# A change to a kernel

A Trainium2 kernel in raw Bass. Each change is traced through the code before it is run; then its result is given, and at the end why.

## The inputs

The reference program's inputs, by name, type and shape:

~~~text
x: float32 [16, 256, 512]
ctx_2048: float32 [16, 256, 512]
L0_attn_Wq: float32 [512, 512]
L0_attn_bq: float32 [512]
L0_attn_Wk: float32 [512, 512]
L0_attn_bk: float32 [512]
L0_attn_Wv: float32 [512, 512]
L0_attn_bv: float32 [512]
L0_attn_Wo: float32 [512, 512]
L0_attn_bo: float32 [512]
L0_attn_slopes: float32 [16]
L0_xattn_ssm_kernel: float32 [32, 512]
L0_xattn_D: float32 [32]
L0_ffn_router_gate: float32 [8, 512]
L0_ffn_expert_gate_up: float32 [8, 512, 512]
L0_ffn_expert_down: float32 [8, 256, 512]
~~~

## The kernel

This version passes the check below. Parts that the changes do not touch are left out, as marked.

~~~python
from contextlib import ExitStack
import concourse.bass as bass
from concourse import mybir
F32 = mybir.dt.float32
F32R = mybir.dt.float32r
BF16 = mybir.dt.bfloat16
I32 = mybir.dt.int32
U32 = mybir.dt.uint32
ALU = mybir.AluOpType
ACT = mybir.ActivationFunctionType
AX_X = mybir.AxisListType.X
P = 128
# ... lines 13 to 17 left out
def wait_apart(engine, semaphore, value, passed):
    engine.wait_ge(semaphore, value)
    engine.sem_inc(passed, 1)
def reciprocal_sqrt(pool, out, variance, var_eps, scratch, step, count, done, passed):
    pool.tensor_scalar(var_eps, variance, EPS, None, ALU.add).then_inc(step, 1)
    wait_apart(pool, step, count + 1, passed)
    pool.tensor_scalar(out.bitcast(I32), var_eps.bitcast(I32), -0.5, RSQRT_MAGIC, ALU.mult, ALU.add).then_inc(step, 1)
    n = 2
    for i in range(NEWTON_STEPS):
        wait_apart(pool, step, count + n, passed)
        pool.tensor_tensor(scratch, var_eps, out, ALU.mult).then_inc(step, 1)
        wait_apart(pool, step, count + (n + 1), passed)
        pool.tensor_tensor(scratch, scratch, out, ALU.mult).then_inc(step, 1)
        wait_apart(pool, step, count + (n + 2), passed)
        pool.tensor_scalar(scratch, scratch, -0.5, 1.5, ALU.mult, ALU.add).then_inc(step, 1)
        wait_apart(pool, step, count + (n + 3), passed)
        last = pool.tensor_tensor(out, out, scratch, ALU.mult)
        n += 4
        if i < NEWTON_STEPS - 1:
            last.then_inc(step, 1)
    last.then_inc(done, 1)
def build_decoder(nc, x, ctx_t, wq_t, bq, wk_t, bk, wv_t, bv, wo_t, bo, slopes,
                  ssm_kernel, ssm_d, router_t, gate_up, down, out):
    B, T, E = x.shape
    H = slopes.shape[0]
    DH = E // H
    TT = T // P
    EC = E // P
    NT = B * TT
    HPC = P // DH
    Q_SCALE = DH ** -0.5
    SH = ssm_kernel.shape[0]
    SD = T // SH
    NE = router_t.shape[1]
    FI = down.shape[1]
    assert TT == 2 and EC == 4 and HPC == 4 and H == 16 and SD == 8 and B % 2 == 0
    x_tiles = x.rearrange("b (t p) e -> p (b t) e", p=P)
    out_tiles = out.rearrange("b (t p) e -> p (b t) e", p=P)
    with ExitStack() as whole:
        def sem(name):
            return whole.enter_context(nc.semaphore(name))
        def sbuf(name, shape, dt=F32, scope=whole):
            return scope.enter_context(nc.sbuf_tensor(name, shape, dt))
        def psum(name, shape, scope):
            return scope.enter_context(nc.psum_tensor(name, shape, F32))
        passed = sem("passed")
        ident = sbuf("ident", [P, P])
        all_stats = sbuf("all_stats", [P, NT, 6])
        all_moments = sbuf("all_moments", [P, NT, 2])
        all_rstd = sbuf("all_rstd", [P, NT])
        var_eps = sbuf("var_eps", [P, NT])
# ... lines 69 to 76 stand in the diff
            x_res = sbuf("x_res", [P, NT, E], scope=later)
            ctx_g = sbuf("ctx_g", [P, EC, GB * T], scope=later)
        x1_load = [sem(f"x1_load{g}") for g in range(2)]
        ctx_load = sem("ctx_load")
        x1_rstd = sem("x1_rstd")
        ctx_view = ctx_t.rearrange("(m p) n -> p m n", p=P)
        x1_rows = nc.dram_tensor("x1_rows", [B * T, E], F32)
        x1_tiles = x1_rows.rearrange("(n p) e -> p n e", p=P)
        kernel_pad = nc.dram_tensor("kernel_pad", [SH, P + E], F32)
        N_TOK = B * T
        TOP = 2
        N_TILES = TOP * N_TOK // P + NE
        TOKEN, BACK, SCORE, PAIR_ROW = 0, 1, 2, 4
        NO_ROW = 1.0e6
        TABLE_ROWS = NE * N_TOK + NE * P
        row_table = nc.dram_tensor("row_table", [TABLE_ROWS, PAIR_ROW], F32)
        xn_rows = nc.dram_tensor("xn_rows", [N_TOK, E], F32)
        with ExitStack() as scope:
            def sb(name, shape, dt=F32):
                return sbuf(name, shape, dt, scope)
            WEIGHT_BUFS = 2
            wq, wk, wv = [[sb(f"{name}_{part}", [P, EC, E], F32R) for part in ("hi", "lo")]
                          for name in ("wq", "wk", "wv")]
            xn_t = [sb(f"xn_t_{part}", [P, EC, T], F32R) for part in ("hi", "lo")]
            w_in = [sb(f"w_in{i}", [P, 2, E]) for i in range(WEIGHT_BUFS)]
            q_hi, q_lo, k_hi, k_lo = [sb(name, [P, EC, T], F32R) for name in ("q_hi", "q_lo", "k_hi", "k_lo")]
            x_in = [sb(f"x_in{i}", [P, TT, E]) for i in range(2)]
            xn = sb("xn", [P, TT, E])
            free_rows = sb("free_rows", [P, TABLE_ROWS // P, PAIR_ROW])
            x1_stats_of = sb("x1_stats_of", [P, TT, 6])
            x1_moments_of = sb("x1_moments_of", [P, TT, 2])
            stats = sb("stats", [P, TT, 6])
            moments = sb("moments", [P, TT, 2])
            rstd = sb("rstd", [P, TT])
            x_mid = [sb(f"x_mid{i}", [P, TT, E]) for i in range(2)]
            wo = [sb(f"wo_{part}", [P, EC, E], F32R) for part in ("hi", "lo")]
            bq_col = sb("bq_col", [P, EC])
            bk_col = sb("bk_col", [P, EC])
            bv_row = sb("bv_row", [P, E])
            bo_row = sb("bo_row", [P, E])
            slope_row = sb("slope_row", [P, H])
            slope_scaled = sb("slope_scaled", [P, H])
            dist_i = sb("dist_i", [P, T + P], I32)
            dist = sb("dist", [P, T + P])
            dist_neg = sb("dist_neg", [P, T + P])
            alibi = [sb(f"alibi{i}", [P, T + P]) for i in range(2)]
# ... lines 123 to 253 left out
            def _(pool):
                pool.memset(ident[:], 0.0).then_inc(consts, 1)
                pool.wait_ge(consts, 1)
                pool.affine_select(out=ident[:], in_=ident[:], compare_op=ALU.not_equal, fill=1.0, base=0,
# ... lines 258 to 307 left out
            def _(pe):
                def x_transposes(k, par, bank_read, read):
                    b = batch(k, par)
                    pe.wait_ge(xn_ready, b * TT + TT)
                    for half in range(2):
                        if bank_read is not None:
                            pe.wait_ge(bank_read, read + half)
                        for c in range(2):
                            for tt in range(TT):
                                e = 2 * half + c
                                last = pe.transpose(ps_proj[:, half, c * T + tt * P:c * T + tt * P + P],
                                                    xn[:, tt, e * P:e * P + P], ident[:])
# ... lines 320 to 348 left out
                def o_transposes(k, par, v_read):
                    pe.wait_ge(o_kept, batch(k, par) * TT + TT)
                    for half in range(2):
                        if v_read is not None:
                            pe.wait_ge(v_kept, v_read + half)
                        for c in range(2):
                            for tt in range(TT):
                                e = 2 * half + c
                                last = pe.transpose(ps_proj[:, half, c * T + tt * P:c * T + tt * P + P],
                                                    o_norm[:, tt, e * P:e * P + P], ident[:])
# ... lines 359 to 376 left out
                def probs_transposes(k, par, h):
# ... lines 378 to 380 left out
                    for jt in range(TT):
                        for tt in range(TT):
                            last = pe.transpose(ps_probs_t[h % 2][:, jt, tt * P:tt * P + P],
                                                probs[h % 2][:, tt, jt * P:jt * P + P], ident[:])
# ... lines 385 to 446 left out
            def _(dve):
# ... lines 448 to 455 left out
                def normalise(k, par, tt):
                    dve.wait_ge(rstd_ready, batch(k, par) + 1)
                    dve.tensor_scalar(xn[:, tt, :], x_in[par][:, tt, :], moments[:, tt, 0:1], rstd[:, tt:tt + 1],
                                      ALU.subtract, ALU.mult).then_inc(xn_ready, 1)
                def keep_t_lo(k, par, to, kept):
                    for half in range(2):
                        dve.wait_ge(kept, batch(k, par) * 4 + (2 * half + 1))
                        dve.tensor_tensor(to[1][:, 2 * half:2 * half + 2, :],
                                          ps_proj[:, half, :].rearrange("p (c t) -> p c t", t=T),
                                          to[0][:, 2 * half:2 * half + 2, :], ALU.subtract).then_inc(kept, 1)
                def keep_q_lo(k, par, half):
                    n = batch(k, par) * (2 * EC) + half * 4
                    for c in range(2):
                        f = 2 * half + c
                        dve.wait_ge(q_kept, n + (2 + c))
                        dve.scalar_tensor_tensor(q_lo[:, f, :], ps_proj[:, half, c * T:c * T + T], bq_col[:, f:f + 1],
                                                 q_hi[:, f, :], ALU.add, ALU.subtract).then_inc(q_kept, 1)
                def keep_k_lo(k, par, half):
                    n = batch(k, par) * (2 * EC) + half * 4
                    for c in range(2):
                        f = 2 * half + c
                        dve.wait_ge(k_kept, n + (2 + c))
                        dve.scalar_tensor_tensor(k_lo[:, f, :], ps_proj[:, half, c * T:c * T + T], bk_col[:, f:f + 1],
                                                 k_hi[:, f, :], ALU.add, ALU.subtract).then_inc(k_kept, 1)
# ... lines 480 to 573 left out
                def split_lo(n):
                    w, half = halves[n]
                    dve.wait_ge(w_hi_ready, n + 1)
                    dve.tensor_tensor(w[1][:, 2 * half:2 * half + 2, :], w_in[n % WEIGHT_BUFS][:],
                                      w[0][:, 2 * half:2 * half + 2, :], ALU.subtract).then_inc(w_ready, 1)
# ... lines 579 to 619 left out
            def _(act):
                def keep_t_hi(k, par, to, done, kept):
                    for half in range(2):
# ... lines 623 to 625 left out
                        act.activation(to[0][:, 2 * half:2 * half + 2, :], ps_proj[:, half, :], ACT.Copy)\
# ... lines 627 to 659 left out
                def keep_probs_t(k, par, h):
# ... lines 661 to 664 left out
                    act.activation(probs_t[h % 2][:], ps_probs_t[h % 2][:], ACT.Copy).then_inc(probs_t_kept[h % 2], 1)
# ... lines 666 to 692 left out
                def split_hi(n):
                    w, half = halves[n]
                    act.wait_ge(w_load[n % WEIGHT_BUFS], n // WEIGHT_BUFS * 16 + 16)
                    act.activation(w[0][:, 2 * half:2 * half + 2, :], w_in[n % WEIGHT_BUFS][:], ACT.Copy)\
# ... lines 697 to 717 left out
        TAP_BUFS = 4
# ... lines 719 to 724 left out
        with ExitStack() as scope:
            def sb(name, shape, dt=F32):
                return sbuf(name, shape, dt, scope)
# ... lines 728 to 752 left out
            Y_START, PRODS_START, XT_START, X2_START = TAP_BUFS, 2, 2, 8
# ... lines 754 to 762 left out
            def _(sp):
                for g in range(2):
# ... lines 765 to 767 left out
                    with sp.Fori(0, SH // TAP_BUFS) as k:
                        for r in range(TAP_BUFS):
                            sp.wait_ge(y_ready, k * TAP_BUFS + (g * SH + r + 1 - TAP_BUFS + Y_START))
# ... lines 771 to 773 left out
            def _(pool):
                def form_pairs(g, k, par):
                    pool.wait_ge(y_ready, k * 2 + (g * SH + par + 1 - 2 + Y_START))
# ... lines 777 to 802 left out
            def _(pe):
                pe.sem_inc(y_ready, Y_START)
                pe.sem_inc(c_xt_done, XT_DONE_START)
                def x_transposes(g, k, par):
# ... lines 807 to 809 left out
                    for c in range(EC):
                        for tt in range(TT):
                            last = pe.transpose(ps_y[par][:, c, tt * P:tt * P + P], xn_g[par][:, tt, c * P:c * P + P],
                                                ident[:])
# ... lines 814 to 826 left out
                for g in range(2):
# ... lines 828 to 837 left out
                    for t in range(GT):
                        bank = ps_y[t % 8 // EC][:, t % EC, :]
                        pe.wait_ge(x2_ready, g * GT + t + 1 - 8 + X2_START)
                        for c in range(EC):
                            last = pe.transpose(bank[:, c * P:c * P + P], q_g[:, c, t * P:t * P + P], ident[:])
                        last.then_inc(zt_done, 1)
            @block.scalar
            def _(act):
                act.sem_inc(c_xt_kept, XT_START)
                for g in range(2):
                    with act.Fori(0, GB // 2) as k:
                        for par in range(2):
# ... lines 850 to 853 left out
                            act.activation(q_g[:, :, ds(k * (2 * T) + par * T, T)], ps_y[par][:, :, 0:T], ACT.Copy)\
# ... lines 855 to 858 left out
            def _(dve):
                dve.sem_inc(prods_ready, PRODS_START)
                dve.sem_inc(x2_ready, X2_START)
                dve.sem_inc(z_ready, Z_START)
                def row(tile, t):
                    return tile[:, ds(t, 1), :].rearrange("p o e -> p (o e)")
                def normalise(g, k, par):
                    n = k * 2 + (par + g * GB)
                    dve.wait_ge(c_xt_done, n + (1 - 2 + XT_DONE_START))
                    for tt in range(TT):
                        t = n * TT + tt
                        dve.tensor_scalar(xn_g[par][:, tt, :], row(x_res, t), all_moments[:, ds(t, 1), 0], all_rstd[:, ds(t, 1)],
                                          ALU.subtract, ALU.mult).then_inc(c_xn, 1)
                def multiply(g, k, par):
                    h, own = k * 2 + (par + g * SH), k * 2 + par
                    dve.wait_ge(y_ready, h + (1 + Y_START))
# ... lines 875 to 926 left out
        BUFS = 4
        AHEAD = 3
        FC = FI // P
        ROUTE_OPS = 24
        assert NE == 8 and N_TILES % RING == 0 and N_BATCHES % 2 == 0 and ROUNDS >= 2 and RING == 2 * BUFS
        with ExitStack() as scope:
            def sb(name, shape, dt=F32):
                return sbuf(name, shape, dt, scope)
            w_gu_lo = sb("w_gu_lo", [P, NE, EC, 2 * FI], F32R)
# ... lines 936 to 940 left out
            def sb_in(part, name, shape, dt=F32):
                return sbuf(name, shape, dt, part)
            with ExitStack() as routing:
                xn_c = [sb_in(routing, f"xn_c{i}", [P, E]) for i in range(2 * BATCH)]
                w_half = [sb_in(routing, f"w_half{i}", [P, 2, 2 * FI]) for i in range(2)]
# ... lines 946 to 978 left out
                tile_start = sb_in(routing, "tile_start", [P, N_TILES])
            with ExitStack() as tiling:
                pair_row = [sb_in(tiling, f"pair_row{i}", [P, PAIR_ROW]) for i in range(RING)]
                take = [sb_in(tiling, f"take{i}", [P, 1], U32) for i in range(RING)]
                back = [sb_in(tiling, f"back{i}", [P, 1], U32) for i in range(RING)]
                srow = [sb_in(tiling, f"srow{i}", [P, E]) for i in range(BUFS)]
                st = [[sb_in(tiling, f"st_{part}{i}", [P, EC, P], F32R) for part in ("hi", "lo")] for i in range(2)]
                silu_g = [sb_in(tiling, f"silu_g{i}", [P, FI]) for i in range(2)]
                hidden = [sb_in(tiling, f"hidden{i}", [P, FI]) for i in range(2)]
                hidden_t = [sb_in(tiling, f"hidden_t{i}", [P, FC, P]) for i in range(2)]
                y_row = [sb_in(tiling, f"y_row{i}", [P, E]) for i in range(BUFS)]
            ps_x = psum("ps_x", [P, 2, E], scope)
            ps_gu = psum("ps_gu", [P, 2, 2 * FI], scope)
            ps_ht = psum("ps_ht", [P, E], scope)
            ps_down = psum("ps_down", [P, 2, E], scope)
            ps_count = psum("ps_count", [P, E], scope)
            ps_logit = [ps_gu[:, i, :] for i in range(2)]
            ps_rank = ps_ht
            router_load = sem("router_load")
            w_load = sem("w_load")
            w_half_load = [sem(f"w_half_load{i}") for i in range(2)]
            w_gu_hi_ready = sem("w_gu_hi_ready")
            w_gu_ready = [sem(f"w_gu_ready{i}") for i in range(2)]
            m_consts = sem("m_consts")
            m_rstd_step = sem("m_rstd_step")
            m_rstd = sem("m_rstd")
            m_stats = sem("m_stats")
            m_moments = sem("m_moments")
            n_ready = sem("n_ready")
            n_stored = [sem(f"n_stored{i}") for i in range(2 * BATCH)]
            nt_done = sem("nt_done")
            nt_kept = sem("nt_kept")
            logits_done = sem("logits_done")
            logits_read = sem("logits_read")
            const_step = sem("const_step")
            route = sem("route")
            gap_ready = sem("gap_ready")
            ratio_ready = sem("ratio_ready")
            chosen_ready = sem("chosen_ready")
            ranked = sem("ranked")
            pair_rows_ready = sem("pair_rows_ready")
            pairs_scattered = [sem(f"pairs_scattered{i}") for i in range(2)]
            summed = sem("summed")
            counted = sem("counted")
            list_step = sem("list_step")
            tiles_known = sem("tiles_known")
            pair_load = [sem(f"pair_load{i}") for i in range(RING)]
            take_ready = sem("take_ready")
            row_load = [sem(f"row_load{i}") for i in range(BUFS)]
            st_done = sem("st_done")
            st_kept = sem("st_kept")
            gu_done = sem("gu_done")
            silu_ready = sem("silu_ready")
            hidden_ready = sem("hidden_ready")
            ht_done = sem("ht_done")
            ht_kept = sem("ht_kept")
            down_done = sem("down_done")
            y_ready = sem("y_row_ready")
            y_scattered = [sem(f"y_scattered{i}") for i in range(BUFS)]
            x2_stored = sem("x2_stored")
            NT_START, HIDDEN_START, DOWN_START, Y_START, KEPT_START = 2, 2, 2, 2, 1
            xn_view = xn_rows.rearrange("(t p) e -> p t e", p=P)
            out_rows = out.rearrange("b t e -> (b t) e")
            X2_STORES = NE
            assert NT == NE * BATCH and 2 * FI == E
            def row(tile, t):
                return tile[:, ds(t, 1), :].rearrange("p o e -> p (o e)")
            def first_round(k):
                return isinstance(k, int) and k == 0
            def rounds(eng, n, per_round, emit):
                for k in (0, None, n - 1):
                    if k is None and n == 2:
                        pass
                    elif k is None:
                        with eng.Fori(1, n - 1) as k:
                            for r in range(per_round):
                                emit(k, r, False)
                    else:
                        for r in range(per_round):
                            emit(k, r, k == n - 1)
            def route_steps(eng, emit):
                rounds(eng, ROUNDS, 2, lambda k, par, last: emit(k, par, last and par == 1))
            def batch_after(k, par):
                return (k, 1) if par == 0 else (k + 1, 0)
            def batch_before(k, par):
                return (k, 0) if par == 1 else (k - 1, 1)
            def batch_no(k, par):
                return k * 2 + par
            def tile_steps(eng, emit):
                rounds(eng, N_TILES // RING, RING, emit)
            def at(kk, r, ahead=0):
                return (kk + 1, r + ahead - RING) if r + ahead >= RING else (kk, r + ahead)
            def exists(last, r, ahead):
                return not (last and r + ahead >= RING)
            def tile_no(kk, r):
                return kk * RING + r
            def split_lo(eng, half, e):
                lo, hi = [w[:, ds(e, 1), 2 * half:2 * half + 2, :].rearrange("p o c f -> p (o c) f")
                          for w in (w_gu_lo, w_gu_hi)]
                eng.tensor_tensor(lo, w_half[half][:], hi, ALU.subtract).then_inc(w_gu_ready[half], 1)
            def turn(kk, r):
                return kk * (RING // BUFS) + r // BUFS
            block = scope.enter_context(nc.Block())
            @block.sync
            def _(sp):
                sp.dma_start(w_router[:], router_t.rearrange("(c p) n -> p c n", p=P)).then_inc(router_load, 16)
                for e in range(NE):
                    sp.wait_ge(n_ready, e * (NT // NE) + 1)
                    if e:
                        sp.wait_ge(x2_stored, e * 16)
                    tiles = slice(e * (NT // X2_STORES), (e + 1) * (NT // X2_STORES))
                    sp.dma_start(out_tiles[:, tiles, :], x_res[:, tiles, :]).then_inc(x2_stored, 16)
                    sp.dma_start(w_down[:, e, :, :], down[e].rearrange("(c p) n -> p c n", p=P)).then_inc(w_load, 16)
# ... lines 1092 to 1101 left out
                def load_pairs(kk, r, last):
                    n = tile_no(kk, r)
                    if not first_round(kk):
                        wait_apart(sp, y_ready, n + 1 - RING + Y_START, passed)
# ... lines 1106 to 1109 left out
                for i in range(BUFS):
                    sp.wait_ge(y_scattered[i], N_TILES // BUFS * 16)
            @block.gpsimd
            def _(pool):
# ... lines 1114 to 1140 left out
                def route_step(k, par, last):
                    if not (first_round(k) and par == 0):
# ... lines 1143 to 1149 left out
                def gather(kk, r):
                    n = tile_no(kk, r)
                    wait_apart(pool, take_ready, n + 1, passed)
                    if not (first_round(kk) and r < BUFS):
                        wait_apart(pool, st_done, n + 1 - BUFS, passed)
                    pool.indirect_dma_start(
                        out=srow[r % BUFS][:], out_offset=None, in_=xn_rows[:, :],
                        in_offset=bass.IndirectOffsetOnAxis(ap=take[r][:, 0:1], axis=0), bounds_check=N_TOK - 1,
                        oob_is_err=False).then_inc(row_load[r % BUFS], 16)
                def tile_step(kk, r, last):
                    if exists(last, r, AHEAD):
                        gather(*at(kk, r, AHEAD))
                    wait_apart(pool, y_ready, tile_no(kk, r) + 1 + Y_START, passed)
                    if not (first_round(kk) and r == 0):
                        wait_apart(pool, y_scattered[(r - 1) % BUFS], turn(kk, r - 1) * 16 + 16, passed)
                    pool.indirect_dma_start(
                        out=out_rows, out_offset=bass.IndirectOffsetOnAxis(ap=back[r][:, 0:1], axis=0),
                        in_=y_row[r % BUFS][:], in_offset=None, bounds_check=N_TOK - 1,
                        oob_is_err=False, compute_op=ALU.add).then_inc(y_scattered[r % BUFS], 16)
# ... lines 1169 to 1174 left out
            @block.tensor
            def _(pe):
                pe.sem_inc(down_done, DOWN_START)
                def n_transposes(k, par, i):
                    t = batch_no(k, par) * BATCH + i
                    pe.wait_ge(n_ready, t + 1)
                    pe.wait_ge(nt_kept, t + 1 - 2 + NT_START)
                    for c in range(EC):
                        last = pe.transpose(ps_x[:, i % 2, c * P:c * P + P], xn_c[par * BATCH + i][:, c * P:c * P + P],
                                            ident[:])
                    last.then_inc(nt_done, 1)
                def logits(k, par, i):
                    t = batch_no(k, par) * BATCH + i
                    pe.wait_ge(nt_kept, t + 1 + NT_START)
                    if i == 0 and not first_round(k):
                        pe.wait_ge(logits_read, batch_no(k, par) - 1)
                    for c in range(EC):
                        last = pe.matmul(ps_logit[par][:, i * NE:i * NE + NE], xt_c[i % 2][:, c, :], w_router[:, c, :],
                                         start=(c == 0), stop=(c == EC - 1))
                    if i == BATCH - 1:
                        last.then_inc(logits_done, 1)
                def rank(k, par):
                    pe.wait_ge(chosen_ready, batch_no(k, par) + 1)
                    cols = BATCH * NE
                    pe.matmul(ps_rank[:, 0:cols], before_b[:], chosen_b[:, :, :], start=True, stop=False)
                    for d in range(1, BATCH):
                        pe.matmul(ps_rank[:, d * NE:cols], ones_b[:], chosen_b[:, 0:BATCH - d, :], start=False, stop=False)
                    pe.matmul(ps_rank[:, 0:cols], ones_b[:], lane_sum_b[:].unsqueeze(1).to_broadcast([P, BATCH, NE]),
                              start=False, stop=True).then_inc(ranked, 1)
                def route_step(k, par, last):
                    for i in range(BATCH):
                        if i + 1 < BATCH:
                            n_transposes(k, par, i + 1)
                        elif not last:
                            n_transposes(*batch_after(k, par), 0)
                        logits(k, par, i)
                        if i == 1 and not (first_round(k) and par == 0):
                            rank(*batch_before(k, par))
                    if last:
                        rank(k, par)
                pe.wait_ge(router_load, 16)
                pe.wait_ge(m_consts, 14)
                n_transposes(0, 0, 0)
                route_steps(pe, route_step)
                pe.wait_ge(summed, N_BATCHES)
                pe.matmul(ps_count[:, 0:NE], ones_b[:], lane_sum_b[:], start=True, stop=True).then_inc(counted, 1)
# ... lines 1221 to 1229 stand in the diff
                def gate_and_up(kk, r, e):
                    n = tile_no(kk, r)
                    pe.wait_ge(st_kept, n * 2 + 2 + KEPT_START)
                    pe.wait_ge(hidden_ready, n + 1 - 2 + HIDDEN_START)
                    for c in range(EC):
                        for x_part, w_part in ((0, 0), (0, 1), (1, 0)):
                            last = pe.matmul(ps_gu[:, r % 2, :], st[r % 2][x_part][:, c, :],
                                             w_gu[w_part][:, ds(e, 1), c, :].rearrange("p o f -> p (o f)"),
                                             start=(c == 0 and w_part == x_part == 0), stop=(c == EC - 1 and x_part == 1))
                    last.then_inc(gu_done, 1)
                def h_transposes(kk, r):
                    n = tile_no(kk, r)
                    pe.wait_ge(hidden_ready, n + 1 + HIDDEN_START)
                    pe.wait_ge(ht_kept, n + KEPT_START)
                    for c in range(FC):
                        last = pe.transpose(ps_ht[:, c * P:c * P + P], hidden[r % 2][:, c * P:c * P + P], ident[:])
                    last.then_inc(ht_done, 1)
                def down_rows(kk, r, e):
                    n = tile_no(kk, r)
                    pe.wait_ge(ht_kept, n + 1 + KEPT_START)
                    pe.wait_ge(y_ready, n + 1 - 2 + Y_START)
                    for c in range(FC):
                        last = pe.matmul(ps_down[:, r % 2, :], hidden_t[r % 2][:, c, :],
                                         w_down[:, ds(e, 1), c, :].rearrange("p o f -> p (o f)"),
                                         start=(c == 0), stop=(c == FC - 1))
                    last.then_inc(down_done, 1)
                def tile_step(kk, r, last):
                    e = expert(kk, r)
                    if exists(last, r, 1):
                        e_next = expert(*at(kk, r, 1))
                    if exists(last, r, 2):
                        s_transposes(*at(kk, r, 2))
                    h_transposes(kk, r)
                    if exists(last, r, 1):
                        gate_and_up(*at(kk, r, 1), e_next)
                    down_rows(kk, r, e)
                pe.wait_ge(w_load, 16 * NE)
                for half in range(2):
                    pe.wait_ge(w_gu_ready[half], NE)
                pe.wait_ge(tiles_known, 1)
                s_transposes(0, 0)
                s_transposes(0, 1)
                gate_and_up(0, 0, expert(0, 0))
                tile_steps(pe, tile_step)
            @block.scalar
            def _(act):
                act.sem_inc(nt_kept, NT_START)
                act.sem_inc(y_ready, Y_START)
                act.sem_inc(st_kept, KEPT_START)
                def split_hi(e):
                    act.wait_ge(x2_stored, e * 16 + 16)
                    for half in range(2):
                        act.wait_ge(w_half_load[half], e * 16 + 16)
                        act.activation(w_gu_hi[:, ds(e, 1), 2 * half:2 * half + 2, :].rearrange("p o c f -> p (o c) f"),
                                       w_half[half][:], ACT.Copy).then_inc(w_gu_hi_ready, 1)
                def score_ratio(k, par):
                    act.wait_ge(gap_ready, batch_no(k, par) + 1)
                    act.activation(ratio[par][:], ratio[par][:], ACT.Exp).then_inc(ratio_ready, 1)
                def route_step(k, par, last):
                    for i in range(BATCH):
                        t = batch_no(k, par) * BATCH + i
                        buf = par * BATCH + i
                        act.wait_ge(n_ready, t + 1)
                        if not first_round(k):
                            act.wait_ge(n_stored[buf], k * 16)
                        act.dma_start(xn_view[:, ds(t, 1), :], xn_c[buf][:].unsqueeze(1)).then_inc(n_stored[buf], 16)
                        act.wait_ge(nt_done, t + 1)
                        act.activation(xt_c[i % 2][:], ps_x[:, i % 2, :], ACT.Copy).then_inc(nt_kept, 1)
                        if i == 1 and not (first_round(k) and par == 0):
                            score_ratio(*batch_before(k, par))
                    if not first_round(k):
                        split_hi(batch_no(k - 1, par))
                    if last:
                        score_ratio(k, par)
                        split_hi(NE - 2)
                        split_hi(NE - 1)
# ... lines 1306 to 1312 stand in the diff
                    act.wait_ge(hidden_ready, n + 1 - 2 + HIDDEN_START)
                    act.activation(silu_g[r % 2][:], ps_gu[:, r % 2, 0:FI], ACT.Silu).then_inc(silu_ready, 1)
                def weigh(kk, r):
                    n = tile_no(kk, r)
                    act.wait_ge(down_done, n + 1 + DOWN_START)
                    if not (first_round(kk) and r < BUFS):
                        act.wait_ge(y_scattered[r % BUFS], turn(kk, r) * 16)
                    act.activation(y_row[r % BUFS][:], ps_down[:, r % 2, :], ACT.Copy,
                                   scale=pair_row[r][:, SCORE:SCORE + 1]).then_inc(y_ready, 1)
                def tile_step(kk, r, last):
                    if exists(last, r, 2):
                        keep_st(*at(kk, r, 2))
                    if exists(last, r, 1):
                        silu_of(*at(kk, r, 1))
                    weigh(kk, r)
                keep_st(0, 0)
                keep_st(0, 1)
                silu_of(0, 0)
                tile_steps(act, tile_step)
            @block.vector
            def _(dve):
                dve.sem_inc(hidden_ready, HIDDEN_START)
                dve.sem_inc(ht_kept, KEPT_START)
                def n_rows(k, par):
                    for i in range(BATCH):
                        t = batch_no(k, par) * BATCH + i
                        buf = par * BATCH + i
                        if not first_round(k):
                            dve.wait_ge(nt_done, t + 1 - 2 * BATCH)
                            dve.wait_ge(n_stored[buf], k * 16)
                        dve.tensor_scalar(xn_c[buf][:], row(x_res, t), all_moments[:, ds(t, 1), 0], all_rstd[:, ds(t, 1)],
                                          ALU.subtract, ALU.mult).then_inc(n_ready, 1)
                def route_batch(k, par):
                    b = batch_no(k, par)
                    steps = [0]
                    def chain(instruction):
                        steps[0] += 1
                        instruction.then_inc(route, 1)
                        wait_apart(dve, route, b * ROUTE_OPS + steps[0], passed)
                    def by_token(tile):
                        return tile[:].unsqueeze(2).to_broadcast([P, BATCH, NE])
                    logit = ps_logit[par][:, 0:BATCH * NE].rearrange("p (t n) -> p t n", n=NE)
                    numbers = backward[:].unsqueeze(1).to_broadcast([P, BATCH, NE])
                    wait_apart(dve, logits_done, b + 1, passed)
                    for s, values in enumerate((logit, rest[:])):
                        chain(dve.tensor_reduce(best[s][:], values, AX_X, ALU.max))
                        chain(dve.tensor_tensor(is_best[:], values, by_token(best[s]), ALU.is_equal))
                        chain(dve.tensor_tensor(is_best[:], is_best[:], numbers, ALU.mult))
                        chain(dve.tensor_reduce(which[:], is_best[:], AX_X, ALU.max))
                        chain(dve.tensor_tensor(one_hot[:, :, s, :], numbers, by_token(which), ALU.is_equal))
                        if s == 0:
                            chain(dve.scalar_tensor_tensor(rest[:], one_hot[:, :, 0, :], -3.0e38, logit, ALU.mult, ALU.add))
                            dve.sem_inc(logits_read, 1)
                    dve.tensor_tensor(chosen_b[:], one_hot[:, :, 0, :], one_hot[:, :, 1, :], ALU.add).then_inc(chosen_ready, 1)
                    dve.tensor_tensor(ratio[par][:], best[1][:], best[0][:], ALU.subtract).then_inc(gap_ready, 1)
                    if not first_round(k):
                        wait_apart(dve, pairs_scattered[par], k * (BATCH * TOP * 16), passed)
                    def run(instruction):
                        steps[0] += 1
                        instruction.then_inc(route, 1)
                        return steps[0]
                    def need(operation):
                        wait_apart(dve, route, b * ROUTE_OPS + operation, passed)
                    run(dve.tensor_copy(pair_rows[par][:, :, :, 0:2], pair[:, ds(b * BATCH, BATCH), :, :]))
                    wait_apart(dve, ratio_ready, b + 1, passed)
                    added = run(dve.tensor_scalar(ratio_sum[:], ratio[par][:], 1.0, None, ALU.add))
                    wait_apart(dve, ranked, b + 1, passed)
                    placed = run(dve.tensor_tensor(place[:], ps_rank[:, 0:BATCH * NE].rearrange("p (t n) -> p t n", n=NE),
                                                   first_row[:].unsqueeze(1).to_broadcast([P, BATCH, NE]), ALU.add))
                    need(added)
                    first_score = run(dve.reciprocal(pair_rows[par][:, :, 0, SCORE], ratio_sum[:]))
                    need(placed)
                    for s in range(TOP):
# ... lines 1386 to 1397 left out
                    dve.sem_inc(pair_rows_ready, 1)
                    need(in_all)
                    need(run(dve.tensor_copy(lane_sum_b[:], lane_sum[:])))
                    dve.sem_inc(summed, 1)
                    assert steps[0] <= ROUTE_OPS
                    dve.sem_inc(route, ROUTE_OPS - steps[0])
                def route_step(k, par, last):
# ... lines 1405 to 1407 left out
                    if not (first_round(k) and par == 0):
# ... lines 1409 to 1418 left out
                        dve.bn_aggr(all_moments[:, t - 1, :], all_stats[:, t - 1, :]).then_inc(m_moments, 1)
                dve.wait_ge(m_consts, 14)
                for n, (to, of) in enumerate(((backward, backward_i), (first_row, first_row_i), (pair, pair_i),
                                              (tile_iota, tile_iota_i))):
                    dve.tensor_copy(to[:], of[:]).then_inc(const_step, 1)
                dve.wait_ge(const_step, 4)
                dve.wait_ge(m_rstd, 1)
                rounds(dve, ROUNDS, 2, route_step)
                step = [0]
                def chain(instruction):
                    step[0] += 1
                    instruction.then_inc(list_step, 1)
                    dve.wait_ge(list_step, step[0])
                dve.wait_ge(counted, 1)
                chain(dve.tensor_scalar(tiles_i[:], ps_count[:, 0:NE], float(P - 1), None, ALU.add))
                chain(dve.tensor_scalar(tiles_i[:], tiles_i[:], 7, None, ALU.arith_shift_right))
                chain(dve.tensor_copy(tiles_f[:], tiles_i[:]))
                chain(dve.tensor_tensor_scan(tile_end[:], ones_f[:], tiles_f[:], 0.0, ALU.mult, ALU.add))
                chain(dve.tensor_tensor(tile_past[:], tile_iota[:].unsqueeze(2).to_broadcast([P, N_TILES, NE]),
                                        tile_end[:].unsqueeze(1).to_broadcast([P, N_TILES, NE]), ALU.is_ge))
                chain(dve.tensor_reduce(tile_expert[:], tile_past[:], AX_X, ALU.add))
                chain(dve.tensor_tensor(tile_past[:], tile_past[:], tiles_f[:].unsqueeze(1).to_broadcast([P, N_TILES, NE]),
                                        ALU.mult))
                chain(dve.tensor_reduce(tile_start[:], tile_past[:], AX_X, ALU.add))
                chain(dve.tensor_tensor(tile_iota[:], tile_iota[:], tile_start[:], ALU.subtract))
                chain(dve.tensor_scalar(tile_iota[:], tile_iota[:], float(P), None, ALU.mult))
                chain(dve.scalar_tensor_tensor(tile_start[:], tile_expert[:], float(N_TOK), tile_iota[:], ALU.mult, ALU.add))
                chain(dve.tensor_copy(tile_row_i[:], tile_start[:]))
                chain(dve.tensor_scalar(tile_expert[:], tile_expert[:], float(NE - 1), None, ALU.min))
                dve.tensor_copy(tile_expert_i[:], tile_expert[:]).then_inc(tiles_known, 1)
                dve.wait_ge(w_gu_hi_ready, 2 * NE - 1)
                split_lo(dve, 0, NE - 1)
                def read_pairs(kk, r):
                    n = tile_no(kk, r)
                    dve.wait_ge(pair_load[r], kk * 16 + 16)
                    if not first_round(kk):
                        dve.wait_ge(y_scattered[r % BUFS], turn(kk, r) * 16 - 16)
                    dve.tensor_copy(take[r][:], pair_row[r][:, TOKEN:TOKEN + 1])
                    dve.tensor_copy(back[r][:], pair_row[r][:, BACK:BACK + 1]).then_inc(take_ready, 1)
                def keep_ht(kk, r):
                    n = tile_no(kk, r)
                    dve.wait_ge(ht_done, n + 1)
                    dve.wait_ge(down_done, n + 1 - 2 + DOWN_START)
                    dve.tensor_copy(hidden_t[r % 2][:].rearrange("p c t -> p (c t)"), ps_ht[:, 0:FI]).then_inc(ht_kept, 1)
                def gated(kk, r):
                    dve.wait_ge(silu_ready, tile_no(kk, r) + 1)
                    dve.tensor_tensor(hidden[r % 2][:], ps_gu[:, r % 2, FI:2 * FI], silu_g[r % 2][:], ALU.mult)\
# ... lines 1466 to 1472 stand in the diff
                        keep_st_lo(*at(kk, r, 2))
                    keep_ht(kk, r)
                    if exists(last, r, AHEAD + 1):
                        read_pairs(*at(kk, r, AHEAD + 1))
                    if exists(last, r, 1):
                        gated(*at(kk, r, 1))
                for r in range(AHEAD + 1):
                    read_pairs(0, r)
                keep_st_lo(0, 0)
                keep_st_lo(0, 1)
                gated(0, 0)
                tile_steps(dve, tile_step)
def kernel(x, ctx_2048, L0_attn_Wq, L0_attn_bq, L0_attn_Wk, L0_attn_bk, L0_attn_Wv, L0_attn_bv,
           L0_attn_Wo, L0_attn_bo, L0_attn_slopes, L0_xattn_ssm_kernel, L0_xattn_D,
           L0_ffn_router_gate, L0_ffn_expert_gate_up, L0_ffn_expert_down):
    import numpy as np
    import concourse.bacc as bacc
    from concourse.bass_utils import run_bass_kernel_spmd
    B, T, E = x.shape
    n_experts, _, two_f = L0_ffn_expert_gate_up.shape
    laid_out = {
        "x": x,
        "ctx_t": np.transpose(ctx_2048, (2, 0, 1)).reshape(E // P, P, B * T)[:, ::-1].reshape(E, B * T),
        "wq_t": np.transpose(L0_attn_Wq), "bq": np.transpose(np.reshape(L0_attn_bq, (E // P, P))),
        "wk_t": np.transpose(L0_attn_Wk), "bk": np.transpose(np.reshape(L0_attn_bk, (E // P, P))),
        "wv_t": np.transpose(L0_attn_Wv), "bv": L0_attn_bv,
        "wo_t": np.transpose(L0_attn_Wo), "bo": L0_attn_bo,
        "slopes": L0_attn_slopes,
        "ssm_kernel": L0_xattn_ssm_kernel, "ssm_d": L0_xattn_D,
        "router_t": np.transpose(L0_ffn_router_gate),
        "gate_up": np.transpose(np.reshape(L0_ffn_expert_gate_up, (n_experts, E, two_f // 2, 2)), (0, 1, 3, 2)),
        "down": L0_ffn_expert_down,
    }
    nc = bacc.Bacc("TRN2", target_bir_lowering=False, num_devices=1)
    arrays, args = {}, []
    for name, a in laid_out.items():
        a = np.ascontiguousarray(a)
        arrays[f"in_{name}"] = a
        args.append(nc.dram_tensor(f"in_{name}", a.shape, mybir.dt.from_np(a.dtype), kind="ExternalInput").ap())
    args.append(nc.dram_tensor("out", (B, T, E), F32, kind="ExternalOutput").ap())
    build_decoder(nc, *args)
    r = run_bass_kernel_spmd(nc, [arrays], core_ids=[0])
    return r.results[0]["out"]
~~~

## The check

Each version is built for the chip and then run in the instruction-level simulator with its race detector on. The run must end, and the outputs must be finite and agree with the reference within bounds. A version can fail by a data race, a semaphore race, a deadlock, NaN or inf, wrong values, a read of memory that it has not written, or a refusal by the build. The simulator fills memory that was never written with NaN and refuses most reads of bytes that still belong to an earlier tile. The race detector takes semaphore waits and drains, with what follows from them, as order. Queue order serves between TensorE's matmuls and transposes, except in the row-tile case below; on another engine it does not order a compute instruction's write after an earlier compute instruction's read, whatever the distance. It also counts as data races, when nothing orders them, two engines on one PSUM bank and 32-partition quadrant, reads included; two matmuls from different row tiles of one tiling mode into one bank and quadrant; and two Pool instructions in which different Q7 cores both read or both write the same 16 partitions, the cores being counted from each operand's start partition. A wait on an engine's compute instruction covers its earlier compute instructions. Most reads of SBUF or PSUM bytes last written under another tensor's name are refused, padding included.

## Change 1, to the kernel above

~~~diff
--- before.py
+++ after.py
@@ -69,8 +69,6 @@
         newton = sbuf("newton", [P, NT])
         GB = B // 2
         GT = GB * TT
-        NE = router_t.shape[1]
-        FI = down.shape[1]
         with ExitStack() as last_of_all:
             w_gu_hi = sbuf("w_gu_hi", [P, NE, EC, 2 * FI], F32R, scope=last_of_all)
         with ExitStack() as later:
@@ -1221,9 +1219,10 @@
                 def s_transposes(kk, r):
                     n = tile_no(kk, r)
                     pe.wait_ge(row_load[r % BUFS], turn(kk, r) * 16 + 16)
-                    pe.wait_ge(st_kept, n * 2 + KEPT_START)
+                    if not (first_round(kk) and r == 0):
+                        pe.wait_ge(st_kept, n * 2 - 2 + KEPT_START)
                     for c in range(EC):
-                        last = pe.transpose(ps_x[:, 0, c * P:c * P + P], srow[r % BUFS][:, c * P:c * P + P], ident[:])
+                        last = pe.transpose(ps_x[:, r % 2, c * P:c * P + P], srow[r % BUFS][:, c * P:c * P + P], ident[:])
                     last.then_inc(st_done, 1)
                 def expert(kk, r):
                     return pe.value_load(tile_expert_i[0:1, ds(tile_no(kk, r), 1)], min_val=0, max_val=NE - 1)
@@ -1306,7 +1305,7 @@
                 route_steps(act, route_step)
                 def keep_st(kk, r):
                     act.wait_ge(st_done, tile_no(kk, r) + 1)
-                    act.activation(st[r % 2][0][:], ps_x[:, 0, :], ACT.Copy).then_inc(st_kept, 1)
+                    act.activation(st[r % 2][0][:], ps_x[:, r % 2, :], ACT.Copy).then_inc(st_kept, 1)
                 def silu_of(kk, r):
                     n = tile_no(kk, r)
                     act.wait_ge(gu_done, n + 1)
@@ -1466,7 +1465,7 @@
                        .then_inc(hidden_ready, 1)
                 def keep_st_lo(kk, r):
                     dve.wait_ge(st_kept, tile_no(kk, r) * 2 + 1 + KEPT_START)
-                    dve.tensor_tensor(st[r % 2][1][:].rearrange("p c t -> p (c t)"), ps_x[:, 0, :],
+                    dve.tensor_tensor(st[r % 2][1][:].rearrange("p c t -> p (c t)"), ps_x[:, r % 2, :],
                                       st[r % 2][0][:].rearrange("p c t -> p (c t)"), ALU.subtract).then_inc(st_kept, 1)
                 def tile_step(kk, r, last):
                     if exists(last, r, 2):
~~~

### Trace

1. Hunks in order.
   - Hunk 1 drops the second `NE = router_t.shape[1]` and `FI = down.shape[1]`.
   - Hunk 2 moves the PE transposes of `s_transposes` from `ps_x[:, 0]` to `ps_x[:, r % 2]`. It lowers the `st_kept` wait from 2n+1 to 2n-1 and drops it for tile 0.
   - Hunk 3 moves the ACT read in `keep_st` to bank r % 2.
   - Hunk 4 moves the DVE read in `keep_st_lo` to bank r % 2. Semaphore `st_kept` is touched by PE, ACT and DVE.

2. Names: are `NE` and `FI` still bound at `w_gu_hi = sbuf(...)`? The top of `build_decoder` has `NE = router_t.shape[1]` and `FI = down.shape[1]`, with equal values. Closed.

3. Banks: `ps_x` is `[P, 2, E]`. EC == 4 gives E = 512, and 512 fp32 are 2048 bytes, one bank per half. RING = 8 is even, so r % 2 equals n % 2. Tile 0 writes and reads bank 0, tile 1 bank 1, and the three indices agree. Operands keep their engines and memories. Closed.

4. Could tile 0 or tile 1 overwrite routing data in `ps_x`? Tile 0 has no `st_kept` wait, and tile 1 waits for 2-2+1 = 1, which `act.sem_inc(st_kept, KEPT_START)` alone gives. The last routing reads of both banks are `act.activation(xt_c[i % 2][:], ps_x[:, i % 2, :], ACT.Copy).then_inc(nt_kept, 1)`. PE has already passed `pe.wait_ge(nt_kept, t + 1 + NT_START)` in `logits` for every t, the last included. That line closes both.

5. Who increments `st_kept`? ACT adds one in `keep_st` (hi) and DVE adds one in `keep_st_lo` (lo), after the start of 1. Before the change, tile n+1 was transposed only at 2n+3, after hi(0..n) and lo(0..n), so the increments came in the single order hi0, lo0, hi1, lo1. Does that order survive?

6. First trips. PE issues `s_transposes(0, 0)` and `s_transposes(0, 1)`; once their rows have landed neither waits for tile 0's copies, so `st_done` can reach 2. ACT issues `keep_st(0, 0)` then `keep_st(0, 1)`, whose only wait is `act.wait_ge(st_done, tile_no(kk, r) + 1)`. DVE's `keep_st_lo(0, 0)` waits for 0+1+1 = 2, which hi0 gives. From there hi1 on ACT and lo0 on DVE both follow hi0, and no line orders one against the other.

7. Next PE wait: `gate_and_up(0, 0, ...)` has `pe.wait_ge(st_kept, n * 2 + 2 + KEPT_START)`, that is 3. Start 1 plus hi0 is 2. The third count can be lo0, as intended, or hi1. With hi1, PE goes on while `st[0][1]`, read as `st[r % 2][x_part][:, c, :]` for x_part = 1, may still be in the making on DVE. The wait is therefore one that increments of two engines can meet.

8. Does another wait order lo0 ahead of that matmul? The other wait is `hidden_ready` for 0+1-2+2 = 1, already met by HIDDEN_START, and DVE increments `hidden_ready` in `gated` only after this `gu_done`. Nothing covers lo0.

9. Middle trip, n = 5. `s_transposes` waits for 5*2-2+1 = 9. The intended content is start 1, hi0..hi3 and lo0..lo3. The alternative is hi0..hi4 (5) and lo0..lo2 (3): also 9, with lo3 still reading bank 1, which tile 5 overwrites. hi4 needs only `st_done` of 5, so that is reachable by the semaphores: the same ambiguity and a possible PE-write against DVE-read conflict. `gate_and_up` for n = 5 waits 13: hi0..hi6 and lo0..lo4 also make 1+7+5 = 13.

10. Is overwriting of `st[r % 2][0]` by `keep_st` of n+2 a further fault? `gate_and_up(n)` is issued in `tile_step` n-1, before `s_transposes` of n+2. The Trainium skill's page "TensorE: Matmul & The Clock Gate" states that matmuls start and complete in program order, so `st_done` covers PE's reads. DVE's lo(n) read of the same tile is covered only by the unsound wait of step 9.

11. Deadlock? Last trip: `exists(last, r, 2)` drops the transposes, `keep_st` and `keep_st_lo` alike, and every lowered wait is below the total. No cycle appears.

12. Weighing. The lowered wait lets ACT's hi(n+1) and DVE's lo(n) increment one semaphore unordered, and PE's wait for 3 is already met by either. The ambiguity exists on every schedule; the data race on `st[0][1]` and the bank conflict are its consequences, and wrong or NaN values depend on timing. The forecast is a report of a semaphore race on `st_kept` at the first `gate_and_up`, with a data race as the next likely label.

Verdict before the run: it fails with a semaphore race (chance of passing: 4 in 100).

### Result

The version failed with a semaphore race.

~~~text
SemaphoreRace: PE (I-7577) waits for semaphore $228 st_kept >= 3, which can be met by Activation (I-10119) (incremented it to 2), DVE (I-11288) (incremented it to 3) and also by Activation (I-10119) (incremented it to 2), Activation (I-10121) (incremented it to 4): on hardware the wait may pass after either.
~~~

## Trying a fix

Step 7 found it: PE's wait for 3 in `gate_and_up` can be met by DVE's lo0 or Activation's hi1 (I-10121), both after hi0 (I-10119). Step 9's `s_transposes` wait mixes them too. A repair needs DVE's copies counted apart, leaving `st_kept` to Activation.

~~~diff
--- before.py
+++ after.py
@@ -1026,4 +1026,5 @@
             st_done = sem("st_done")
             st_kept = sem("st_kept")
+            st_lo_kept = sem("st_lo_kept")
             gu_done = sem("gu_done")
             silu_ready = sem("silu_ready")
@@ -1220,6 +1221,6 @@
                     n = tile_no(kk, r)
                     pe.wait_ge(row_load[r % BUFS], turn(kk, r) * 16 + 16)
-                    if not (first_round(kk) and r == 0):
-                        pe.wait_ge(st_kept, n * 2 - 2 + KEPT_START)
+                    if not (first_round(kk) and r < 2):
+                        pe.wait_ge(st_lo_kept, n - 1)
                     for c in range(EC):
                         last = pe.transpose(ps_x[:, r % 2, c * P:c * P + P], srow[r % BUFS][:, c * P:c * P + P], ident[:])
@@ -1229,5 +1230,5 @@
                 def gate_and_up(kk, r, e):
                     n = tile_no(kk, r)
-                    pe.wait_ge(st_kept, n * 2 + 2 + KEPT_START)
+                    pe.wait_ge(st_lo_kept, n + 1)
                     pe.wait_ge(hidden_ready, n + 1 - 2 + HIDDEN_START)
                     for c in range(EC):
@@ -1465,7 +1466,7 @@
                        .then_inc(hidden_ready, 1)
                 def keep_st_lo(kk, r):
-                    dve.wait_ge(st_kept, tile_no(kk, r) * 2 + 1 + KEPT_START)
+                    dve.wait_ge(st_kept, tile_no(kk, r) + 1 + KEPT_START)
                     dve.tensor_tensor(st[r % 2][1][:].rearrange("p c t -> p (c t)"), ps_x[:, r % 2, :],
-                                      st[r % 2][0][:].rearrange("p c t -> p (c t)"), ALU.subtract).then_inc(st_kept, 1)
+                                       st[r % 2][0][:].rearrange("p c t -> p (c t)"), ALU.subtract).then_inc(st_lo_kept, 1)
                 def tile_step(kk, r, last):
                     if exists(last, r, 2):
~~~

Each semaphore now has one incrementing engine. `st_lo_kept` at n+1 means lo(n), which itself waited for hi(n), so both parts are ready for the matmuls; n-1 means both readers have left the bank before tile n overwrites it. `st_done` still guards the reuse of `st`. The risks are one more semaphore, with `st_kept` already at $228, and a left-out line that uses `st_kept`. Both look small, and no wait forms a cycle. Chance of passing: 91 in 100.

The patched version passed the check.

The pass confirms that counting DVE's copies apart cures the fault (not run on a chip). Both banks and tile 1's early start stay; one semaphore is added. "Step 9's `s_transposes` wait mixes them too" is false for that step's tile 5: hi4 follows lo3. It is true of tile 2, whose wait was also 3. The wait for `n - 1` adds no order, since `gate_and_up(n-2)` already waits for it, and no run tested it alone. "A repair needs DVE's copies counted apart" is too strong: by the rule below, a wait in `keep_st` for lo(n-1) would also restore the order (not run).

## Why change 1 failed

Where every increment is one, as on `st_kept`, a wait for a count is safe from an uncounted increment if that increment is ordered after the wait or after the counted ones. In the passing kernel `pe.wait_ge(st_kept, n * 2 + KEPT_START)` held hi1 behind lo0.

A chip could be harmed (not run): PE may read `st[0][1]` early, and tile 2 may overwrite bank 0 under lo0, a collision that the Trainium skill's PSUM page calls an error.

The trace in hindsight. Steps 6 and 7 decided it, with the right pair and value 3.

Step 9 is false: "hi4 needs only `st_done` of 5, so that is reachable by the semaphores". `keep_st(4)` follows `weigh(1)`, which needs `down_rows(1)`, hence `keep_ht(1)`, issued on DVE after lo3. So hi4 follows lo3; likewise hi6 follows lo5, so 13 cannot be made with lo0..lo4.

Step 10's "covered only by the unsound wait of step 9" is false from n = 1, where hi(n+2) follows `weigh(n-1)` and so lo(n+1).

Step 12's unordered "hi(n+1) and DVE's lo(n)" holds for n = 0 and 1 only.

The bank conflict is real at tile 2 against lo0, not at tile 5; the patched version lacks it, since PE waits for lo0 before it transposes tile 2.

To carry over. When a second buffer lets a producer run ahead, check, for each wait on a semaphore that several engines increment, that every increment the wait does not count is ordered after the wait or after the increments it counts, starting with the prologue trips. Before extending the fault to later trips, follow the waits of the other stages, which may restore the order.
